# Start-up path of the fused attention and feed-forward kernel: split first weight load, smaller constant loads, first context-key normalisation moved to ScalarE, load order changed

A Trainium2 kernel in raw Bass, reviewed for correctness before it was run.

## The reference

~~~python
import numpy as np
import jax
import jax.numpy as jnp
def _softmax(x, axis=-1):
    return jax.nn.softmax(x, axis=axis)
def _gelu(x):
    return jax.nn.gelu(x, approximate=True)
def _silu(x):
    return jax.nn.silu(x)
def _sigmoid(x):
    return jax.nn.sigmoid(x)
def _layernorm(x, axis=-1, eps=1e-05):
    m = jnp.mean(x, axis=axis, keepdims=True)
    v = jnp.var(x, axis=axis, keepdims=True)
    return (x - m) / jnp.sqrt(v + eps)
def _scatter_add(tgt, idx, src, axis=0):
    return tgt.at[idx].add(src)
def _segment_sum(src, seg, n):
    return jax.ops.segment_sum(src, seg, n)
kernel_name = 'mk_flamingo_gated_d1_seqx_r8_0d9f3b'
def setup_inputs(seed: int=0):
    np.random.seed(seed)
    _w = jnp.asarray
    def _rec_inputs():
        import jax
        import jax.numpy as jnp
        _rk = jax.random.key(seed)
        x = 7.22e-05 + 1 * jax.random.normal(jax.random.fold_in(_rk, 1), (16, 64, 256), jnp.float32)
        _lenS = 64 - jax.random.randint(jax.random.fold_in(_rk, 7), (16,), 0, max(1, 64 // 4) + 1, jnp.int32)
        _lenS2 = 64 - jax.random.randint(jax.random.fold_in(_rk, 8), (16,), 0, max(1, 64 // 4) + 1, jnp.int32)
        _ctx_2048P = jax.random.normal(jax.random.fold_in(_rk, 11), (16, 16, 256), jnp.float32)
        _ctx_2048c = jax.random.dirichlet(jax.random.fold_in(_rk, 511), 0.3 * jnp.ones((16,), jnp.float32), (16, 64))
        _ctx_2048t = jnp.einsum('bsk,bkd->bsd', _ctx_2048c, _ctx_2048P)
        _ctx_2048t = _ctx_2048t * jax.lax.rsqrt(jnp.mean(jnp.square(_ctx_2048t)) + 1e-12) * 0.953939
        ctx_2048 = -0.000514642 + 1.00011 * (_ctx_2048t + 0.3 * jax.random.normal(jax.random.fold_in(_rk, 611), (16, 64, 256), jnp.float32))
        _g = jax.random.normal(jax.random.fold_in(_rk, 9001), (2, 1), jnp.float32)
        _g = jnp.sign(_g) * jnp.maximum(jnp.abs(_g), 1.0) + (_g == 0) * 1.0
        g_xattn = _g[0]
        g_ffn = _g[1]
        return (x, ctx_2048, g_xattn, g_ffn)
    x, ctx_2048, g_xattn, g_ffn = _rec_inputs()
    def _L0_xattn_setup():
        import jax, jax.numpy as jnp
        import numpy as np
        HIDDEN = 256
        NUM_HEADS = 16
        NUM_KV_HEADS = 4
        HEAD_DIM = 128
        ROPE_THETA = 10000.0
        EPS = 1e-06
        def rms_norm(x, w, eps=EPS):
            var = jnp.mean(jnp.square(x), axis=-1, keepdims=True)
            return x * jax.lax.rsqrt(var + eps) * w
        def rope_cache(L, head_dim, theta, dtype):
            inv_freq = 1.0 / theta ** (jnp.arange(0, head_dim, 2, dtype=jnp.float32) / head_dim)
            t = jnp.arange(L, dtype=jnp.float32)
            freqs = jnp.outer(t, inv_freq)
            emb = jnp.concatenate([freqs, freqs], -1)
            cos = jnp.cos(emb).astype(dtype)[None, :, None, :]
            sin = jnp.sin(emb).astype(dtype)[None, :, None, :]
            return (cos, sin)
        def rotate_half(x):
            x1, x2 = jnp.split(x, 2, axis=-1)
            return jnp.concatenate([-x2, x1], axis=-1)
        key = jax.random.key(seed)
        ks = jax.random.split(key, 10)
        B, L, T = (2, 256, 64)
        q_out = NUM_HEADS * HEAD_DIM
        kv_out = NUM_KV_HEADS * HEAD_DIM
        s = lambda fan_in: 1.0 / np.sqrt(fan_in)
        return {'x': jax.random.normal(ks[0], (B, L, HIDDEN), jnp.float32), 'h_ctx_kv': jax.random.normal(ks[1], (B, T, HIDDEN), jnp.float32), 'wq': jax.random.normal(ks[2], (HIDDEN, q_out), jnp.float32) * s(HIDDEN), 'wk': jax.random.normal(ks[3], (HIDDEN, kv_out), jnp.float32) * s(HIDDEN), 'wv': jax.random.normal(ks[4], (HIDDEN, kv_out), jnp.float32) * s(HIDDEN), 'wo': jax.random.normal(ks[5], (q_out, HIDDEN), jnp.float32) * s(q_out), 'wk_ctx': jax.random.normal(ks[6], (HIDDEN, kv_out), jnp.float32) * s(HIDDEN), 'wv_ctx': jax.random.normal(ks[7], (HIDDEN, kv_out), jnp.float32) * s(HIDDEN), 'q_norm_w': jnp.ones((HEAD_DIM,), jnp.float32), 'k_norm_w': jnp.ones((HEAD_DIM,), jnp.float32)}
    _L0_xattn_all = _L0_xattn_setup()
    _L0_xattn_in = {k: v for k, v in _L0_xattn_all.items() if k in ('wq', 'wk', 'wv', 'wo', 'wk_ctx', 'wv_ctx', 'q_norm_w', 'k_norm_w')}
    del _L0_xattn_all
    def _L0_ffn_setup():
        import jax, jax.numpy as jnp
        import numpy as np
        B, S, H, I = (1, 64, 256, 768)
        def _quantized_matmul(x, w, scale):
            wq = w.astype(jnp.float8_e4m3fn).astype(x.dtype)
            y = jnp.einsum('bsi,io->bso', x, wq)
            return y * scale
        key = jax.random.key(seed)
        ks = jax.random.split(key, 7)
        return {'x': jax.random.normal(ks[0], (B, S, H), dtype=jnp.float32), 'gate_w': jax.random.normal(ks[1], (H, I), dtype=jnp.float32) * 0.02, 'up_w': jax.random.normal(ks[2], (H, I), dtype=jnp.float32) * 0.02, 'down_w': jax.random.normal(ks[3], (I, H), dtype=jnp.float32) * 0.02, 'gate_scale': jax.random.uniform(ks[4], (I,), dtype=jnp.float32, minval=0.5, maxval=1.5), 'up_scale': jax.random.uniform(ks[5], (I,), dtype=jnp.float32, minval=0.5, maxval=1.5), 'down_scale': jax.random.uniform(ks[6], (H,), dtype=jnp.float32, minval=0.5, maxval=1.5)}
    _L0_ffn_all = _L0_ffn_setup()
    _L0_ffn_in = {k: v for k, v in _L0_ffn_all.items() if k in ('gate_w', 'up_w', 'down_w', 'gate_scale', 'up_scale', 'down_scale')}
    del _L0_ffn_all
    return {'x': x, 'ctx_2048': ctx_2048, 'g_xattn': g_xattn, 'g_ffn': g_ffn, 'L0_xattn_wq': _L0_xattn_in['wq'], 'L0_xattn_wk': _L0_xattn_in['wk'], 'L0_xattn_wv': _L0_xattn_in['wv'], 'L0_xattn_wo': _L0_xattn_in['wo'], 'L0_xattn_wk_ctx': _L0_xattn_in['wk_ctx'], 'L0_xattn_wv_ctx': _L0_xattn_in['wv_ctx'], 'L0_xattn_q_norm_w': _L0_xattn_in['q_norm_w'], 'L0_xattn_k_norm_w': _L0_xattn_in['k_norm_w'], 'L0_ffn_gate_w': _L0_ffn_in['gate_w'], 'L0_ffn_up_w': _L0_ffn_in['up_w'], 'L0_ffn_down_w': _L0_ffn_in['down_w'], 'L0_ffn_gate_scale': _L0_ffn_in['gate_scale'], 'L0_ffn_up_scale': _L0_ffn_in['up_scale'], 'L0_ffn_down_scale': _L0_ffn_in['down_scale']}
def reference(x, ctx_2048, g_xattn, g_ffn, L0_xattn_wq, L0_xattn_wk, L0_xattn_wv, L0_xattn_wo, L0_xattn_wk_ctx, L0_xattn_wv_ctx, L0_xattn_q_norm_w, L0_xattn_k_norm_w, L0_ffn_gate_w, L0_ffn_up_w, L0_ffn_down_w, L0_ffn_gate_scale, L0_ffn_up_scale, L0_ffn_down_scale):
    import jax
    import jax.numpy as jnp
    def _L0_xattn_ref(x, h_ctx_kv, wq, wk, wv, wo, wk_ctx, wv_ctx, q_norm_w, k_norm_w):
        import jax, jax.numpy as jnp
        import numpy as np
        HIDDEN = 256
        NUM_HEADS = 16
        NUM_KV_HEADS = 4
        HEAD_DIM = 128
        ROPE_THETA = 10000.0
        EPS = 1e-06
        def rms_norm(x, w, eps=EPS):
            var = jnp.mean(jnp.square(x), axis=-1, keepdims=True)
            return x * jax.lax.rsqrt(var + eps) * w
        def rope_cache(L, head_dim, theta, dtype):
            inv_freq = 1.0 / theta ** (jnp.arange(0, head_dim, 2, dtype=jnp.float32) / head_dim)
            t = jnp.arange(L, dtype=jnp.float32)
            freqs = jnp.outer(t, inv_freq)
            emb = jnp.concatenate([freqs, freqs], -1)
            cos = jnp.cos(emb).astype(dtype)[None, :, None, :]
            sin = jnp.sin(emb).astype(dtype)[None, :, None, :]
            return (cos, sin)
        def rotate_half(x):
            x1, x2 = jnp.split(x, 2, axis=-1)
            return jnp.concatenate([-x2, x1], axis=-1)
        B, L, _ = x.shape
        T = h_ctx_kv.shape[1]
        rep = NUM_HEADS // NUM_KV_HEADS
        q = (x @ wq).reshape(B, L, NUM_HEADS, HEAD_DIM)
        k = (x @ wk).reshape(B, L, NUM_KV_HEADS, HEAD_DIM)
        v = (x @ wv).reshape(B, L, NUM_KV_HEADS, HEAD_DIM)
        q = rms_norm(q, q_norm_w)
        k = rms_norm(k, k_norm_w)
        k_ctx = (h_ctx_kv @ wk_ctx).reshape(B, T, NUM_KV_HEADS, HEAD_DIM)
        v_ctx = (h_ctx_kv @ wv_ctx).reshape(B, T, NUM_KV_HEADS, HEAD_DIM)
        k_ctx = rms_norm(k_ctx, k_norm_w)
        cos, sin = rope_cache(L, HEAD_DIM, ROPE_THETA, x.dtype)
        q = q * cos + rotate_half(q) * sin
        k = k * cos + rotate_half(k) * sin
        k_full = jnp.concatenate([k_ctx, k], axis=1)
        v_full = jnp.concatenate([v_ctx, v], axis=1)
        k_full = jnp.repeat(k_full, rep, axis=2)
        v_full = jnpp_repeat = jnp.repeat(v_full, rep, axis=2)
        i = jnp.arange(L)[:, None]
        j = jnp.arange(L)[None, :]
        causal = jnp.where(j > i, -jnp.inf, 0.0).astype(x.dtype)
        mask = jnp.concatenate([jnp.zeros((L, T), x.dtype), causal], axis=1)
        scale = 1.0 / np.sqrt(HEAD_DIM)
        scores = jnp.einsum('blhd,bmhd->bhlm', q, k_full) * scale + mask
        probs = jax.nn.softmax(scores, axis=-1)
        out = jnp.einsum('bhlm,bmhd->blhd', probs, v_full)
        out = out.reshape(B, L, NUM_HEADS * HEAD_DIM)
        return out @ wo
    def _L0_ffn_ref(x, gate_w, up_w, down_w, gate_scale, up_scale, down_scale):
        import jax, jax.numpy as jnp
        import numpy as np
        B, S, H, I = (1, 64, 256, 768)
        def _quantized_matmul(x, w, scale):
            wq = w.astype(jnp.float8_e4m3fn).astype(x.dtype)
            y = jnp.einsum('bsi,io->bso', x, wq)
            return y * scale
        gate = jax.nn.silu(_quantized_matmul(x, gate_w, gate_scale))
        up = _quantized_matmul(x, up_w, up_scale)
        fuse = gate * up
        return _quantized_matmul(fuse, down_w, down_scale)
    x = x + jnp.tanh(g_xattn[0]) * _L0_xattn_ref(_layernorm(x, axis=-1), ctx_2048, L0_xattn_wq, L0_xattn_wk, L0_xattn_wv, L0_xattn_wo, L0_xattn_wk_ctx, L0_xattn_wv_ctx, L0_xattn_q_norm_w, L0_xattn_k_norm_w)
    x = x + jnp.tanh(g_ffn[0]) * _L0_ffn_ref(_layernorm(x, axis=-1), L0_ffn_gate_w, L0_ffn_up_w, L0_ffn_down_w, L0_ffn_gate_scale, L0_ffn_up_scale, L0_ffn_down_scale)
    return x
_drawn_inputs = setup_inputs
def setup_inputs(seed=0):
    import zlib
    import numpy as np
    out = dict(_drawn_inputs(seed))
    spreads = {'L0_xattn_q_norm_w': (1.0, 0.2), 'L0_xattn_k_norm_w': (1.0, 0.541)}
    factors = {'L0_ffn_gate_scale': 5.877, 'L0_ffn_up_scale': 6.804, 'L0_ffn_down_scale': 6.607}
    for name, (base, spread) in spreads.items():
        noise = np.random.default_rng([zlib.crc32(name.encode()), seed]).standard_normal(out[name].shape)
        drawn = base * np.exp(spread * noise) if base else spread * noise
        out[name] = jnp.asarray(drawn.astype(out[name].dtype))
    for name, factor in factors.items():
        out[name] = (out[name] * factor).astype(out[name].dtype)
    return out
~~~

## The kernel before

This version passed the check below.

Parts that the change does not touch are left out, as marked.

~~~python
import math
from contextlib import ExitStack
import numpy as np
import concourse.bass as bass
from concourse import mybir
BATCHES, LEN, HID = 16, 64, 256
HEADS, GROUPS, DIM = 16, 4, 128
FF = 768
P = 128
TILES = BATCHES // 2
STEPS = TILES * GROUPS
HPG = HEADS // GROUPS
GW = HPG * DIM
KC = HID // P
FC = FF // P
HALF = DIM // 2
LN_EPS = 1e-5
RMS_EPS = 1e-6
MASKED = -1e30
FF_IN_SCALE = 64.0
E4M3_MIN_NORMAL = 2.0 ** -6
E4M3_ROUNDER = 1.5 * 2.0 ** 20
E4M3_OVERFLOW = 2.0 ** 120 / 460.0 * 256.0
EXPONENT_BITS = 0x7F800000
C_COS, C_SIN, C_MASK, C_ID, C_ALL = 0, DIM, 2 * DIM, 2 * DIM + LEN, 2 * DIM + LEN + P
S_KW, S_GATES, S_GATE, S_UP, S_ALL = 0, 1, 3, 3 + FC, 3 + 2 * FC
KV_KINDS = ("k_ctx", "k_self", "v_ctx", "v_self")
CHUNKS = [("kv", 0), ("kv", 1), ("q", 0), ("kv", 2), ("kv", 3), ("q", 1), ("q", 2), ("q", 3),
          ("gate", 0), ("gate", 1), ("up", 0), ("up", 1),
          ("o", 0), ("o", 1), ("o", 2), ("o", 3), ("down", 0), ("down", 1)]
FF_CHUNKS = [c for c in CHUNKS if c[0] in ("gate", "up", "down")]
WIDE = 4
NATIVE_TILES = {"kv": (3, 3, 3, 3), "q": (2, 2, 2, 2), "o": (3, 3, 2, 2)}
SPLIT_AT = {5: [("q", 0)], 6: [("q", 1), ("kv", 0)], 8: [("q", 2), ("kv", 1)], 9: [("q", 3), ("kv", 2)], 10: [("kv", 3)],
            11: [("o", 2)], 12: [("o", 3)], 13: [("o", 0)], 14: [("o", 1)]}
HIGH_PART_AT = {3: ("q", 0), 4: ("q", 1), 5: ("kv", 0), 6: ("q", 2), 7: ("kv", 1), 8: ("q", 3), 9: ("kv", 2), 10: ("kv", 3),
                11: ("o", 2), 12: ("o", 3), 13: ("o", 0), 14: ("o", 1)}
SPLIT_ORDER = [c for at in sorted(SPLIT_AT) for c in SPLIT_AT[at]]
ROUND_AT = {0: 0, 1: 1, 2: 2, 3: 3, 4: 4, 7: 5}
NAN_AT = 4
TOKENS_SPLIT_FROM = min(NATIVE_TILES["kv"][1::2] + NATIVE_TILES["q"])
TOKENS_RAW_UNTIL = max(NATIVE_TILES["kv"][1::2] + NATIVE_TILES["q"])
CTX_SPLIT_FROM = min(NATIVE_TILES["kv"][0::2])
FF_LATE = {4 * t + 6 + n: (t, piece) for t in range(TILES) for n, piece in enumerate((0, 1, 2, None))}
SHORT_OF_VECTOR = (3, STEPS + 1)
SCALE_DOWN_AT = {STEPS - 2 - FC + c: c for c in range(FC)}
LAST_STEP = STEPS + 7
WARM_MATMULS, WARM_COLS, KEEP_WARM = 11, 384, 4
# ... lines 49 to 56 left out
def build(nc, x, ctx_in, wq, wk, wv, wo, wk_ctx, wv_ctx,
# ... lines 58 to 60 left out
    ALU, ACT, AX = mybir.AluOpType, mybir.ActivationFunctionType, mybir.AxisListType
    with ExitStack() as stack:
        def sb(name, shape, dt=f32):
            return stack.enter_context(nc.sbuf_tensor(name, shape, dt))
        def bank(name):
            return stack.enter_context(nc.psum_tensor(name, [P, 512], f32))
        def sem(name):
            return stack.enter_context(nc.semaphore(name))
        const = sb("const", [P, C_ALL])
        mask = sb("mask", [P, LEN], bf16)
        ident_bf = sb("ident_bf", [P, P], bf16)
        ident = const[:, C_ID:C_ID + P]
        minus_half = sb("minus_half", [P, HPG])
        rope = sb("rope", [P, 4, DIM])
        small = sb("small", [P, S_ALL])
        k_w_col = small[:, S_KW:S_KW + 1]
        gates = small[:, S_GATES:S_GATES + 2]
        tanh_gates = sb("tanh_gates", [P, 2])
        tanh_scale = sb("tanh_scale", [P, FC])
        fuse_scale = sb("fuse_scale", [P, FC])
        down_rows = sb("down_rows", [P, HID])
        x_sb = sb("x_sb", [P, TILES, HID])
        ctx_t = sb("ctx_t", [P, 2, KC, P])
        xn = sb("xn", [P, HID])
        stage = sb("stage", [P, len(FF_CHUNKS), FF])
        with nc.sbuf_tensor("kv_raw", [P, 4, KC, GW], f32) as kv_raw, \
                nc.sbuf_tensor("q_raw", [P, GROUPS, KC, GW], f32) as q_raw, \
                nc.sbuf_tensor("o_raw", [P, GROUPS, HPG, HID], f32) as o_raw:
# ... lines 89 to 118 left out
        ot_lo = sb("ot_lo", [P, HPG, P], f32r)
        squares = sb("squares", [P, HPG, DIM], bf16)
        ssq = sb("ssq", [P, HPG])
        ssq_eps = sb("ssq_eps", [P, HPG])
        q_scale = sb("q_scale", [P, 2, 4])
        row_max = sb("row_max", [P, 4])
        exp_bias = sb("exp_bias", [P, 4])
        row_sum = sb("row_sum", [P, 4])
        row_inv = sb("row_inv", [P, 4])
        k_ssq = sb("k_ssq", [P, HPG])
        k_var = sb("k_var", [P, HPG])
        k_inv = sb("k_inv", [P, HPG])
        ln_stats = sb("ln_stats", [P, 6])
        ln_mean = sb("ln_mean", [P, 2])
        ln_var = sb("ln_var", [P, 1])
        ln_inv = sb("ln_inv", [P, 1])
        x2_stats = sb("x2_stats", [P, 6])
        x2_mean = sb("x2_mean", [P, 2])
        x2_var = sb("x2_var", [P, 1])
# ... lines 138 to 143 left out
        fuse_lo = sb("fuse_lo", [P, FC, P], f32r)
        down_y = fuse[:, :, :].rearrange("p a n -> p (a n)")
        ps_t, ps_q, ps_s, ps_o, ps_f, ps_k, ps_y, ps_p = (
            bank(n) for n in ("ps_transposed", "ps_q", "ps_scores", "ps_attn", "ps_ff", "ps_kv", "ps_y", "ps_probs"))
        UP_BANK = (ps_o, ps_p, ps_y)
        ident_in, const_in, rows_in, small_in, down_rows_in, x0_in, x1_in, x_in = (
            sem(n) for n in ("ident_in", "const_in", "rows_in", "small_in", "down_rows_in", "x0_in", "x1_in", "x_in"))
        ctx_in_sem = [sem(f"ctx_in_{i}") for i in range(2)]
        chunk_in = [sem(f"chunk_in_{i}") for i in range(len(CHUNKS))]
        out_done = sem("out_done")
        half_set = sem("half_set")
        tables_ready = sem("tables_ready")
        gates_ready = sem("gates_ready")
        scales_ready = sem("scales_ready")
        w_hi_ready, w_lo_ready = sem("w_hi_ready"), sem("w_lo_ready")
        quant_exp, quant_round, quant_sum, quant_diff, quant_nan, quant_done = (
            sem(n) for n in ("quant_exp", "quant_round", "quant_sum", "quant_diff", "quant_nan", "quant_done"))
        quant_ready, peak_ready, bad_ready, nan_spread, ones_set = (
            sem(n) for n in ("quant_ready", "peak_ready", "bad_ready", "nan_spread", "ones_set"))
# ... lines 163 to 200 left out
        def at_step(u, k):
            return step(u, k) if isinstance(u, int) else None
        def kv_bank(u, m, j):
            return (ps_k, ps_f, ps_o, ps_p)[j] if first_tile(u, m) else ps_k
        def ff_bank(u, m, piece):
# ... lines 206 to 220 left out
        def last_tile(u, m):
            return isinstance(u, int) and tile(u, m) == TILES - 1
        def four(ap):
            return ap[:, :].rearrange("p (h d) -> p h d", h=4)
        def rotated(ap):
# ... lines 226 to 242 left out
        def _(sp):
# ... lines 244 to 247 left out
            ff_parts = {"gate": gate_w, "up": up_w, "down": down_w}
            def load_chunk(n):
                kind, i = CHUNKS[n]
                if kind == "kv":
                    sp.dma_start(raw_chunk(kind, i), kv_parts[i]).then_inc(chunk_in[n], 16)
                elif kind == "q":
                    sp.dma_start(raw_chunk(kind, i), wq[i]).then_inc(chunk_in[n], 16)
                elif kind == "o":
                    sp.dma_start(raw_chunk(kind, i), wo[i]).then_inc(chunk_in[n], 16)
                else:
                    sp.dma_start(staged(n), ff_parts[kind][i]).then_inc(chunk_in[n], 16)
            def load_context(t):
                if t >= 2:
                    if native("kv", 0, t - 2):
                        sp.wait_ge(kv_made["k_ctx"], t - 1)
                    if native("kv", 2, t - 2):
                        sp.wait_ge(kv_made["v_ctx"], t - 1)
                    if t - 2 >= CTX_SPLIT_FROM:
                        sp.wait_ge(ctx_lo_ready, context_split(t - 2))
                sp.dma_start(ctx_t[:, t % 2, :, :].rearrange("p c n -> p (c n)"), ctx_cols[:, t, :])\
                  .then_inc(ctx_in_sem[t % 2], 16)
            def store_tile(t):
                sp.wait_ge(result_ready, t + 1)
                sp.dma_start(out_rows[:, t, :], x_sb[:, t, :]).then_inc(out_done, 16)
            sp.dma_start(x_sb[:, 0, :], x_rows[:, 0, :]).then_inc(x0_in, 16)
            sp.dma_start(const[:, C_ID:C_ID + P], constants[:, C_ID:C_ID + P]).then_inc(ident_in, 16)
            load_context(0)
            for n in range(2):
                load_chunk(n)
            sp.dma_start(rope[:, :, :].rearrange("p a n -> p (a n)"),
                         norm_rows.rearrange("(a n) -> a n", a=1).broadcast_to([P, 4 * DIM])).then_inc(rows_in, 16)
            sp.dma_start(const[:, 0:C_ID], constants[:, 0:C_ID]).then_inc(const_in, 16)
            load_chunk(2)
            sp.dma_start(small[:, :], columns).then_inc(small_in, 16)
            for n in range(3, 5):
                load_chunk(n)
            sp.dma_start(x_sb[:, 1, :], x_rows[:, 1, :]).then_inc(x1_in, 16)
            load_context(1)
            for n in range(5, len(CHUNKS)):
                if n == CHUNKS.index(("o", 0)):
                    sp.dma_start(x_sb[:, 2:TILES, :], x_rows[:, 2:TILES, :]).then_inc(x_in, 16)
                load_chunk(n)
            sp.dma_start(down_rows[:, :], down_scale.rearrange("(a n) -> a n", a=1).broadcast_to([P, HID]))\
# ... lines 291 to 295 left out
            for t in range(TILES - 4, TILES):
                store_tile(t)
            sp.wait_ge(out_done, 16 * TILES)
        @block.tensor
        def _(pe):
# ... lines 301 to 304 left out
            def low_passes(dst, lhs, rhs):
                for i in range(KC):
                    last = nc.tensor.matmul(dst, lhs(1, i), rhs(0, i), start=False, stop=(i == KC - 1))
                return last
            def one_pass(dst, lhs, weights):
                for i in range(KC):
                    last = nc.tensor.matmul(dst, lhs(i), weights[:, i, :], start=(i == 0), stop=(i == KC - 1))
                return last
            def weights_ready(kind, i, t):
                if t == 0:
                    pe.wait_ge(chunk_in[CHUNKS.index((kind, i))], 16)
                if t == NATIVE_TILES[kind][i]:
                    pe.wait_ge(w_lo_ready, SPLIT_ORDER.index((kind, i)) + 1)
# ... lines 318 to 351 left out
            def turn_context_keys(u, k):
                m, j = divmod(k, GROUPS)
                if j == 1 and is_tile(u, m + 1):
                    pe.wait_ge(kc_ready, tile(u, m + 1) + 1)
                    turn(ps_t, [kn[:, h, :] for h in range(GROUPS)]).then_inc(kc_turned, 1)
            def warm_up():
                pe.wait_ge(ones_set, 1)
                for i in range(WARM_MATMULS):
                    nc.tensor.matmul(ps_y[:, 0:WARM_COLS], ones_bf[:, 0:P], ones_bf[:, :], start=(i == 0),
                                     stop=(i == WARM_MATMULS - 1))
            def first_projections():
                pe.wait_ge(xn_ready, 1)
                pe.wait_ge(ident_in, 16)
                turn(ps_t, [xn[:, i * P:(i + 1) * P] for i in range(KC)]).then_inc(xc_turned, 1)
                for i in range(KEEP_WARM):
                    nc.tensor.matmul(ps_y[:, 0:2 * P], ones_bf[:, 0:P], ones_bf[:, 0:2 * P], start=(i == 0),
                                     stop=(i == KEEP_WARM - 1))
                keys_values(0, -4)
                keys_values(0, -3)
                weights_ready("q", 0, 0)
                one_pass(ps_q[:, :], lambda i: xt_raw[:, 0, i, :], q_raw[:, 0]).then_inc(q_made, 1)
                pe.wait_ge(kc_ready, 1)
                turn(ps_t, [kn_first[:, h, :] for h in range(GROUPS)]).then_inc(kc_turned, 1)
                keys_values(0, -2)
                pe.wait_ge(ks_ready, 1)
                pe.wait_ge(kc_stored, 1)
                turn(ps_t, [kn[:, h, :] for h in range(GROUPS)]).then_inc(ks_turned, 1)
# ... lines 379 to 405 left out
            def feed_forward(u, slot):
# ... lines 407 to 433 left out
                if piece is None:
# ... lines 435 to 439 left out
                    else:
                        pe.wait_ge(down_weighted, FC)
                    for c in range(FC):
                        if last_tile(u, ff_m):
# ... lines 444 to 452 left out
                    last.then_inc(down_made, 1)
            def keys_values(u, k):
                m, j = divmod(k, GROUPS)
                par, nxt = m % 2, (m + 1) % 2
# ... lines 457 to 598 left out
        def _(act):
# ... lines 600 to 663 left out
            def one_step(u, k):
# ... lines 665 to 678 left out
                if is_step(u, k) and at_step(u, k) != 0:
                    act.wait_ge(q_turned, step(u, k) + 1)
                    nc.scalar.activation(qt[:, :, :, :], ps_t[:, :].rearrange("p (h r l) -> p r h l", h=HPG, r=2),
                                         ACT.Copy).then_inc(qt_ready, 1)
                if j == 1 and is_tile(u, m + 1):
                    t1 = tile(u, m + 1)
                    act.wait_ge(kv_made["k_ctx"], t1 + 1)
                    if is_step(u, k):
                        act.wait_ge(q_squared, step(u, k) + 1)
                    if is_tile(u, m):
                        act.wait_ge(ks_var_ready, t1)
                    square_heads(kv_bank(u, m + 1, 0), k_ssq).then_inc(kc_squared, 1)
                slot = FF_LATE.get(k - 1)
                if slot and not last_tile(u, slot[0]) and at_step(u, k) != STEPS + 1:
# ... lines 693 to 699 left out
                if j == 2 and is_tile(u, m + 1):
                    t1 = tile(u, m + 1)
                    act.wait_ge(ks_roped, t1 + 1)
                    act.wait_ge(kc_var_ready, t1 + 1)
                    act.wait_ge(q_squared if is_step(u, k + 1) else kc_squared,
                                step(u, k + 1) + 1 if is_step(u, k + 1) else t1 + 1)
                    square_heads(kv_bank(u, m + 1, 1), k_ssq).then_inc(ks_squared, 1)
                if j == 0 and is_tile(u, m + 1):
                    act.wait_ge(xc_turned, tile(u, m + 1) + 1)
# ... lines 709 to 723 left out
                if is_step(u, k - 1):
                    act.wait_ge(probs_turned, step(u, k - 1) + 1)
                    nc.scalar.activation(pt[:, :], ps_p[:, :], ACT.Copy).then_inc(pt_ready, 1)
                slot = FF_LATE.get(k)
                if slot and last_tile(u, slot[0]):
# ... lines 729 to 734 left out
                if j == 1 and is_tile(u, m + 1):
                    act.wait_ge(kc_turned, tile(u, m + 1) + 1)
                    nc.scalar.activation(kt[:, nxt, :, 2:0:-1, :],
                                         ps_t[:, :].rearrange("p (g c m) -> p g c m", g=GROUPS, c=2), ACT.Copy,
                                         scale=k_w_col).then_inc(kc_stored, 1)
                if is_step(u, k):
                    act.wait_ge(bias_ready, step(u, k) + 1)
# ... lines 742 to 748 left out
                if j == 3 and is_tile(u, m + 2) and m + 2 >= CTX_SPLIT_FROM:
                    act.wait_ge(ctx_in_sem[par], 16 * ((m + 2) // 2 + 1))
                    if is_tile(u, m):
                        act.wait_ge(kv_made["v_ctx"], tile(u, m) + 1)
                    nc.scalar.activation(xt[0][:, par, KC:2 * KC, :], ctx_t[:, par, :, :], ACT.Copy)\
                        .then_inc(ctx_hi_ready, 1)
            def first_keys():
                act.wait_ge(xc_turned, 1)
                nc.scalar.activation(xt_raw[:, 0, :, :].rearrange("p c n -> p (c n)"), ps_t[:, 0:HID], ACT.Copy)\
                    .then_inc(xt_raw_ready, 1)
                act.wait_ge(kv_made["k_ctx"], 1)
                square_heads(kv_bank(0, 0, 0), k_ssq).then_inc(kc_squared, 1)
                act.wait_ge(kv_made["k_self"], 1)
                act.wait_ge(kc_squared, 1)
                act.wait_ge(kc_var_ready, 1)
                square_heads(kv_bank(0, 0, 1), k_ssq).then_inc(ks_squared, 1)
                act.wait_ge(small_in, 16)
                act.wait_ge(kc_turned, 1)
                nc.scalar.activation(kt[:, 0, :, 2:0:-1, :],
                                     ps_t[:, :].rearrange("p (g c m) -> p g c m", g=GROUPS, c=2), ACT.Copy,
                                     scale=k_w_col).then_inc(kc_stored, 1)
                nc.scalar.activation(tanh_gates[:, :], gates, ACT.Tanh).then_inc(gates_ready, 1)
                act.wait_ge(q_sin_ready, 1)
                act.wait_ge(ks_squared, 1)
                square_heads(ps_q, ssq).then_inc(q_squared, 1)
                act.wait_ge(ks_turned, 1)
# ... lines 775 to 778 left out
                nc.scalar.activation(qt[:, :, :, :], ps_y[:, :].rearrange("p (h r l) -> p r h l", h=HPG, r=2),
                                     ACT.Copy).then_inc(qt_ready, 1)
                copy_values(0, -1)
            first_keys()
            run_steps(act, one_step)
        @block.vector
        def _(dve):
            def as_f32(ap):
                return ap.bitcast(f32)
            def split_weights(u, k):
                for kind, i in SPLIT_AT.get(at_step(u, k), ()):
                    dve.wait_ge(w_hi_ready, SPLIT_ORDER.index((kind, i)) + 1)
                    tiles = NATIVE_TILES[kind][i]
                    if kind == "kv":
                        dve.wait_ge(kv_made[KV_KINDS[i]], tiles)
                    elif kind == "q":
                        dve.wait_ge(q_made, (tiles - 1) * GROUPS + i + 1)
# ... lines 796 to 801 left out
            def rounding_constant(i):
                n = CHUNKS.index(FF_CHUNKS[i])
                dve.wait_ge(chunk_in[n], 16)
                if i > WIDE:
                    dve.wait_ge(quant_done, i)
# ... lines 807 to 815 left out
            def round_weights(i):
# ... lines 817 to 819 left out
                nc.vector.tensor_tensor(staged(n), staged(n), quant_m[:, :], ALU.subtract)\
                    .then_inc(quant_diff if kind == "down" else quant_ready, 1)
            def out_of_range(i):
                n = CHUNKS.index(FF_CHUNKS[i])
# ... lines 824 to 828 left out
                else:
                    dve.wait_ge(quant_ready, i + 1)
                    nc.vector.tensor_reduce(ff_peak[:, i:i + 1], staged(n), AX.X,
                                            ALU.max, apply_absolute_value=True).then_inc(peak_ready, 1)
                if i == WIDE - 1:
                    dve.wait_ge(peak_ready, WIDE)
                    nc.vector.tensor_scalar(ff_bad[:, :], ff_peak[:, :], E4M3_OVERFLOW, 0.0, ALU.mult, ALU.mult)\
                        .then_inc(bad_ready, 1)
            def rope_table(n):
                dve.wait_ge(const_in, 16)
                dve.wait_ge(rows_in, 16)
                col = C_COS if n % 2 == 0 else C_SIN
                nc.vector.tensor_tensor(rope[:, n, :], const[:, col:col + DIM], rope[:, n, :], ALU.mult)\
                    .then_inc(tables_ready, 1)
            def mask_tables():
                nc.vector.tensor_copy(mask[:, :], const[:, C_MASK:C_MASK + LEN]).then_inc(tables_ready, 1)
                dve.wait_ge(ident_in, 16)
                nc.vector.tensor_copy(ident_bf[:, :], ident).then_inc(tables_ready, 1)
            def scales():
                dve.wait_ge(small_in, 16)
                nc.vector.tensor_scalar(tanh_scale[:, :], small[:, S_GATE:S_GATE + FC], 0.5 / FF_IN_SCALE, None, ALU.mult)\
                    .then_inc(scales_ready, 1)
                nc.vector.scalar_tensor_tensor(fuse_scale[:, :], small[:, S_GATE:S_GATE + FC], 0.5 / FF_IN_SCALE ** 2,
                                               small[:, S_UP:S_UP + FC], ALU.mult, ALU.mult).then_inc(scales_ready, 1)
            def down_row_scale():
                dve.wait_ge(gates_ready, 1)
# ... lines 855 to 925 left out
            def one_step(u, k):
# ... lines 927 to 977 left out
                if j == 2 and is_tile(u, m + 1):
                    dve.wait_ge(ks_squared, tile(u, m + 1) + 1)
                    dve.wait_ge(kc_inv_ready, tile(u, m + 1) + 1)
                    nc.vector.tensor_scalar(k_var[:, :], k_ssq[:, :], 1.0 / DIM, RMS_EPS, ALU.mult, ALU.add)\
                        .then_inc(ks_var_ready, 1)
                if at_step(u, k) in SHORT_OF_VECTOR:
                    attention_low(u, k)
                if is_step(u, k):
                    dve.wait_ge(scores_made, step(u, k) + 1)
                    nc.vector.tensor_reduce(row_max[:, :], four(ps_s), AX.X, ALU.max).then_inc(max_ready, 1)
                    dve.wait_ge(max_ready, step(u, k) + 1)
                    dve.wait_ge(q_scale_ready, step(u, k) + 1)
# ... lines 990 to 1012 left out
                if j == 2 and is_tile(u, m + 2):
                    nc.vector.bn_aggr(ln_mean[:, :], ln_stats[:, :]).then_inc(ln_averaged, 1)
                    dve.wait_ge(ln_averaged, ln_count)
                    if is_tile(u, m + 1):
                        dve.wait_ge(ln_inv_ready, ln_count - 1)
                    nc.vector.tensor_scalar(ln_var[:, :], ln_mean[:, 1:2], LN_EPS, None, ALU.add).then_inc(ln_var_ready, 1)
                if j == 1 and is_tile(u, m - 1):
                    nc.vector.bn_aggr(x2_mean[:, :], x2_stats[:, :]).then_inc(x2_averaged, 1)
# ... lines 1021 to 1043 left out
            def normalize(t):
                dve.wait_ge(x0_in if t == 0 else x1_in, 16)
                nc.vector.bn_stats(ln_stats[:, :], x_sb[:, t, :]).then_inc(ln_counted, 1)
                dve.wait_ge(ln_counted, t + 1)
                nc.vector.bn_aggr(ln_mean[:, :], ln_stats[:, :]).then_inc(ln_averaged, 1)
                dve.wait_ge(ln_averaged, t + 1)
                if t:
                    dve.wait_ge(ln_inv_ready, t)
                nc.vector.tensor_scalar(ln_var[:, :], ln_mean[:, 1:2], LN_EPS, None, ALU.add).then_inc(ln_var_ready, 1)
                dve.wait_ge(ln_inv_ready, t + 1)
                if t:
                    dve.wait_ge(xc_turned, t)
                nc.vector.tensor_scalar(xn[:, :], x_sb[:, t, :], ln_mean[:, 0:1], ln_inv[:, 0:1],
                                        ALU.subtract, ALU.mult).then_inc(xn_ready, 1)
            def first_keys_and_queries():
                by_head = k_inv[:, :].unsqueeze(2).broadcast_to([P, HPG, DIM])
                dve.wait_ge(kc_squared, 1)
                nc.vector.tensor_scalar(k_var[:, :], k_ssq[:, :], 1.0 / DIM, RMS_EPS, ALU.mult, ALU.add)\
                    .then_inc(kc_var_ready, 1)
                for n in (2, 3, 0, 1):
                    rope_table(n)
                dve.wait_ge(kc_inv_ready, 1)
                nc.vector.tensor_tensor(kn_first[:, :, :], four(kv_bank(0, 0, 0)), by_head, ALU.mult).then_inc(kc_ready, 1)
                dve.wait_ge(ks_squared, 1)
                nc.vector.tensor_scalar(k_var[:, :], k_ssq[:, :], 1.0 / DIM, RMS_EPS, ALU.mult, ALU.add)\
                    .then_inc(ks_var_ready, 1)
                dve.wait_ge(tables_ready, 4)
                nc.vector.tensor_tensor(k_cos[:, :, :], four(kv_bank(0, 0, 1)), over_heads(rope[:, 2, :]), ALU.mult)
                nc.vector.tensor_tensor(halves(k_sin[:, :, :]), rotated(four(kv_bank(0, 0, 1))),
                                        halves(over_heads(rope[:, 3, :])), ALU.mult).then_inc(ks_roped, 1)
                dve.wait_ge(q_made, 1)
                nc.vector.tensor_tensor(q_rot[:, :, :], four(ps_q), over_heads(rope[:, 0, :]), ALU.mult)\
                    .then_inc(q_cos_ready, 1)
                nc.vector.tensor_tensor(halves(q_sin[:, :, :]), rotated(four(ps_q)), halves(over_heads(rope[:, 1, :])),
                                        ALU.mult).then_inc(q_sin_ready, 1)
                dve.wait_ge(ks_added, 1)
                dve.wait_ge(ks_inv_ready, 1)
                nc.vector.tensor_tensor(kn[:, :, :], k_cos[:, :, :], by_head, ALU.mult).then_inc(ks_ready, 1)
                dve.wait_ge(q_sin_ready, 1)
                nc.vector.tensor_tensor(q_rot[:, :, :], q_rot[:, :, :], q_sin[:, :, :], ALU.add).then_inc(q_rot_ready, 1)
# ... lines 1084 to 1087 left out
            dve.wait_ge(q_squared, 1)
            nc.vector.tensor_scalar(ssq_eps[:, :], ssq[:, :], DIM * RMS_EPS, None, ALU.add).then_inc(ssq_moved, 1)
            scales()
            run_steps(dve, one_step)
        @block.gpsimd
        def _(pool):
            def inverse_root(dst, src):
                return nc.gpsimd.tensor_tensor(dst, src, minus_half[:, 0:src.shape[1]], ALU.pow)
            def fuse_rest(u, slot):
# ... lines 1097 to 1099 left out
                if piece is not None and not last_tile(u, ff_m):
                    count = tile(u, ff_m) * 3 + piece + 1
                    hi = fuse_hi[:, 2 * piece:2 * piece + 2, :]
                    pool.wait_ge(fuse_hi_ready, count)
                    nc.gpsimd.tensor_tensor(fuse_lo[:, 2 * piece:2 * piece + 2, :], fuse_part(u, ff_m, piece), hi.bitcast(f32),
                                            ALU.subtract).then_inc(fuse_lo_ready, 1)
                if piece is None and not last_tile(u, ff_m):
                    pool.wait_ge(down_scaled, tile(u, ff_m) + 1)
                    nc.gpsimd.tensor_tensor(x_tile(u, ff_m), down_y, x_tile(u, ff_m), ALU.add)\
                        .then_inc(result_ready, 1)
            def quantize_store(i):
                kind, c = FF_CHUNKS[i]
                pool.wait_ge(quant_nan, c + 1)
                nc.gpsimd.tensor_tensor(w_down[:, c * (FC // 2):(c + 1) * (FC // 2), :].rearrange("p c n -> p (c n)"),
                                        staged(CHUNKS.index(FF_CHUNKS[i])), quant_m[:, :], ALU.add)\
                    .then_inc(quant_done, 1)
            def one_step(u, k):
                m, j = divmod(k, GROUPS)
                if j == 1 and is_tile(u, m + 1):
                    t1 = tile(u, m + 1)
                    pool.wait_ge(kc_var_ready, t1 + 1)
                    if is_tile(u, m):
                        pool.wait_ge(ks_ready, t1)
                    inverse_root(k_inv[:, :], k_var[:, :]).then_inc(kc_inv_ready, 1)
                fuse_rest(u, FF_LATE.get(k - 1))
                if j == 2 and is_tile(u, m + 1):
                    t1 = tile(u, m + 1)
                    pool.wait_ge(ks_roped, t1 + 1)
                    nc.gpsimd.tensor_tensor(k_cos[:, :, :], k_cos[:, :, :], k_sin[:, :, :], ALU.add)\
                        .then_inc(ks_added, 1)
                if is_step(u, k + 1):
                    pool.wait_ge(q_sin_ready, step(u, k + 1) + 1)
                    nc.gpsimd.tensor_tensor(q_rot[:, :, :], q_rot[:, :, :], q_sin[:, :, :], ALU.add)\
                        .then_inc(q_rot_ready, 1)
                if ROUND_AT.get(k - 1, 0) >= WIDE:
                    quantize_store(ROUND_AT[k - 1])
                if j == 2 and is_tile(u, m + 1):
                    t1 = tile(u, m + 1)
                    pool.wait_ge(ks_var_ready, t1 + 1)
                    pool.wait_ge(kc_ready, t1 + 1)
                    inverse_root(k_inv[:, :], k_var[:, :]).then_inc(ks_inv_ready, 1)
                    pool.wait_ge(ks_added, t1 + 1)
                    pool.wait_ge(ks_inv_ready, t1 + 1)
                    nc.gpsimd.tensor_tensor(kn[:, :, :], k_cos[:, :, :],
                                            k_inv[:, :].unsqueeze(2).broadcast_to([P, HPG, DIM]), ALU.mult)\
                        .then_inc(ks_ready, 1)
                if is_step(u, k + 1):
                    pool.wait_ge(ssq_moved, step(u, k + 1) + 1)
                    if is_step(u, k - 1):
                        pool.wait_ge(exp_ready, step(u, k - 1) + 1)
                    inverse_root(q_scale[:, (k + 1) % 2, :], ssq_eps[:, :]).then_inc(q_scale_ready, 1)
                if j == 2 and is_tile(u, m + 2):
                    pool.wait_ge(ln_var_ready, tile(u, m + 2) + 1)
                    if is_tile(u, m + 1):
                        pool.wait_ge(xn_ready, tile(u, m + 1) + 1)
                    inverse_root(ln_inv[:, :], ln_var[:, :]).then_inc(ln_inv_ready, 1)
                if j == 1 and is_tile(u, m - 1):
                    pool.wait_ge(x2_var_ready, tile(u, m - 1) + 1)
                    if is_tile(u, m - 2):
                        pool.wait_ge(x2_ready, tile(u, m - 2) + 1)
                    inverse_root(x2_inv[:, :], x2_var[:, :]).then_inc(x2_inv_ready, 1)
                if is_step(u, k):
                    pool.wait_ge(inv_ready, step(u, k) + 1)
                    nc.gpsimd.tensor_tensor(probs[:, :, :], probs[:, :, :],
                                            row_inv[:, :].unsqueeze(2).broadcast_to([P, 4, P]), ALU.mult).then_inc(probs_ready, 1)
            def first_roots():
                pool.wait_ge(half_set, 1)
                pool.wait_ge(ln_var_ready, 1)
                inverse_root(ln_inv[:, :], ln_var[:, :]).then_inc(ln_inv_ready, 1)
                pool.wait_ge(kc_var_ready, 1)
                inverse_root(k_inv[:, :], k_var[:, :]).then_inc(kc_inv_ready, 1)
                pool.wait_ge(ks_var_ready, 1)
                pool.wait_ge(kc_ready, 1)
                inverse_root(k_inv[:, :], k_var[:, :]).then_inc(ks_inv_ready, 1)
                pool.wait_ge(ks_roped, 1)
                nc.gpsimd.tensor_tensor(k_cos[:, :, :], k_cos[:, :, :], k_sin[:, :, :], ALU.add).then_inc(ks_added, 1)
                pool.wait_ge(ln_var_ready, 2)
                pool.wait_ge(xn_ready, 1)
                inverse_root(ln_inv[:, :], ln_var[:, :]).then_inc(ln_inv_ready, 1)
                pool.wait_ge(ssq_moved, 1)
                inverse_root(q_scale[:, 0, :], ssq_eps[:, :]).then_inc(q_scale_ready, 1)
            nc.gpsimd.memset(ones_bf[:, :], 1.0).then_inc(ones_set, 1)
            nc.gpsimd.memset(minus_half[:, :], -0.5).then_inc(half_set, 1)
            first_roots()
            run_steps(pool, one_step)
_INS = ["x", "ctx", "wq", "wk", "wv", "wo", "wk_ctx", "wv_ctx", "gate_w", "up_w", "down_w", "down_scale",
        "norm_rows", "columns", "constants"]
def laid_out(inputs):
    given = {name: np.asarray(a, dtype=np.float32) for name, a in inputs.items()}
    attn, ffn = (lambda n: given["L0_xattn_" + n]), (lambda n: given["L0_ffn_" + n])
    def by_partition(w):
        return w.reshape(KC, P, GW).transpose(1, 0, 2).reshape(P, KC * GW)
    def swapped(w):
        return np.concatenate([w[HALF:], w[:HALF]])
    columns = np.zeros((P, S_ALL), np.float32)
    columns[:, S_KW] = attn("k_norm_w")
    columns[:, S_GATES] = given["g_xattn"][0]
    columns[:, S_GATES + 1] = given["g_ffn"][0]
    columns[:, S_GATE:S_GATE + FC] = ffn("gate_scale").reshape(FC, P).T
    columns[:, S_UP:S_UP + FC] = ffn("up_scale").reshape(FC, P).T
    q_w, k_w = attn("q_norm_w"), attn("k_norm_w")
    return {
        "x": given["x"].reshape(TILES, 2, LEN, HID)[:, ::-1].reshape(TILES * P, HID),
        "ctx": given["ctx_2048"].reshape(TILES, P, KC, P).transpose(3, 0, 2, 1).reshape(P, TILES * KC * P),
        "wq": attn("wq").reshape(KC, P, GROUPS, GW).transpose(2, 1, 0, 3).reshape(GROUPS, P, KC * GW),
        "wk": by_partition(attn("wk")), "wv": by_partition(attn("wv")),
        "wo": attn("wo").reshape(GROUPS, HPG, P, HID).transpose(0, 2, 1, 3).reshape(GROUPS, P, HPG * HID),
        "wk_ctx": by_partition(attn("wk_ctx")), "wv_ctx": by_partition(attn("wv_ctx")),
        "gate_w": ffn("gate_w").reshape(KC, P, FF), "up_w": ffn("up_w").reshape(KC, P, FF),
        "down_w": ffn("down_w").reshape(2, FC // 2, P, HID).transpose(0, 2, 1, 3).reshape(2, P, FC // 2 * HID),
        "down_scale": ffn("down_scale"),
        "norm_rows": np.concatenate([q_w, swapped(q_w), k_w, swapped(k_w)]),
        "columns": columns, "constants": shape_constants(),
    }
def shape_constants():
    inv_freq = (1.0 / 10000.0 ** (np.arange(0, DIM, 2, dtype=np.float32) / DIM)).astype(np.float32)
    angles = np.outer(np.arange(LEN, dtype=np.float32), inv_freq)
    angles = np.concatenate([angles, angles], -1)
    sign = np.where(np.arange(DIM) < HALF, -1.0, 1.0).astype(np.float32)
    table = np.zeros((P, C_ALL), np.float32)
    table[:, C_COS:C_COS + DIM] = np.tile(np.cos(angles), (2, 1))
    table[:, C_SIN:C_SIN + DIM] = np.tile(np.sin(angles) * sign, (2, 1))
    late = np.arange(LEN)[None, :] > np.arange(LEN)[:, None]
    table[:, C_MASK:C_MASK + LEN] = np.tile(np.where(late, MASKED, 0.0), (2, 1))
    table[:, C_ID:C_ID + P] = np.eye(P)
    return table
def kernel(**inputs):
    import concourse.bacc as bacc
    from concourse.bass_utils import run_bass_kernel_spmd
    nc = bacc.Bacc("TRN2", target_bir_lowering=False, num_devices=1)
    arrays, args = {}, []
    given = laid_out(inputs)
    for name, a in ((name, np.ascontiguousarray(given[name])) for name in _INS):
        arrays[f"in_{name}_dram"] = a
        args.append(nc.dram_tensor(f"in_{name}_dram", a.shape, mybir.dt.from_np(a.dtype), kind="ExternalInput").ap())
    args.append(nc.dram_tensor("out_0_dram", (TILES * P, HID), mybir.dt.float32, kind="ExternalOutput").ap())
# ... lines 1236 to 1240 left out
~~~

## The change

The change shortens the time before the first attention step. The first key weight arrives as two transfers, so its first matmul can start on half of it. The norm weights are loaded once and their halves swapped by access pattern on VectorE, and the causal mask travels with the small column table. ScalarE normalises the first context keys, and a separate `own_inv` lets GpSimd compute the self-key inverse root without waiting for them. One feed-forward chunk is also loaded before the last query weight.

~~~diff
--- before.py
+++ after.py
@@ -21,13 +21,13 @@
 E4M3_MIN_NORMAL = 2.0 ** -6
 E4M3_ROUNDER = 1.5 * 2.0 ** 20
 E4M3_OVERFLOW = 2.0 ** 120 / 460.0 * 256.0
 EXPONENT_BITS = 0x7F800000
-C_COS, C_SIN, C_MASK, C_ID, C_ALL = 0, DIM, 2 * DIM, 2 * DIM + LEN, 2 * DIM + LEN + P
-S_KW, S_GATES, S_GATE, S_UP, S_ALL = 0, 1, 3, 3 + FC, 3 + 2 * FC
+C_COS, C_SIN, C_ID, C_ALL = 0, DIM, 2 * DIM, 2 * DIM + P
+S_KW, S_GATES, S_GATE, S_UP, S_MASK, S_ALL = 0, 1, 3, 3 + FC, 3 + 2 * FC, 3 + 2 * FC + LEN
 KV_KINDS = ("k_ctx", "k_self", "v_ctx", "v_self")
-CHUNKS = [("kv", 0), ("kv", 1), ("q", 0), ("kv", 2), ("kv", 3), ("q", 1), ("q", 2), ("q", 3),
-          ("gate", 0), ("gate", 1), ("up", 0), ("up", 1),
+CHUNKS = [("kv", 0), ("kv", 1), ("q", 0), ("kv", 2), ("kv", 3), ("q", 1), ("q", 2), ("gate", 0),
+          ("q", 3), ("gate", 1), ("up", 0), ("up", 1),
           ("o", 0), ("o", 1), ("o", 2), ("o", 3), ("down", 0), ("down", 1)]
 FF_CHUNKS = [c for c in CHUNKS if c[0] in ("gate", "up", "down")]
 WIDE = 4
 NATIVE_TILES = {"kv": (3, 3, 3, 3), "q": (2, 2, 2, 2), "o": (3, 3, 2, 2)}
@@ -70,8 +70,9 @@
         mask = sb("mask", [P, LEN], bf16)
         ident_bf = sb("ident_bf", [P, P], bf16)
         ident = const[:, C_ID:C_ID + P]
         minus_half = sb("minus_half", [P, HPG])
+        norm_w = sb("norm_w", [P, 2, DIM])
         rope = sb("rope", [P, 4, DIM])
         small = sb("small", [P, S_ALL])
         k_w_col = small[:, S_KW:S_KW + 1]
         gates = small[:, S_GATES:S_GATES + 2]
@@ -124,8 +125,9 @@
         row_max = sb("row_max", [P, 4])
         exp_bias = sb("exp_bias", [P, 4])
         row_sum = sb("row_sum", [P, 4])
         row_inv = sb("row_inv", [P, 4])
+        own_inv = sb("own_inv", [P, HPG])
         k_ssq = sb("k_ssq", [P, HPG])
         k_var = sb("k_var", [P, HPG])
         k_inv = sb("k_inv", [P, HPG])
         ln_stats = sb("ln_stats", [P, 6])
@@ -149,8 +151,9 @@
         ident_in, const_in, rows_in, small_in, down_rows_in, x0_in, x1_in, x_in = (
             sem(n) for n in ("ident_in", "const_in", "rows_in", "small_in", "down_rows_in", "x0_in", "x1_in", "x_in"))
         ctx_in_sem = [sem(f"ctx_in_{i}") for i in range(2)]
         chunk_in = [sem(f"chunk_in_{i}") for i in range(len(CHUNKS))]
+        first_half_in = sem("first_half_in")
         out_done = sem("out_done")
         half_set = sem("half_set")
         tables_ready = sem("tables_ready")
         gates_ready = sem("gates_ready")
@@ -271,12 +274,13 @@
                 sp.dma_start(out_rows[:, t, :], x_sb[:, t, :]).then_inc(out_done, 16)
             sp.dma_start(x_sb[:, 0, :], x_rows[:, 0, :]).then_inc(x0_in, 16)
             sp.dma_start(const[:, C_ID:C_ID + P], constants[:, C_ID:C_ID + P]).then_inc(ident_in, 16)
             load_context(0)
-            for n in range(2):
-                load_chunk(n)
-            sp.dma_start(rope[:, :, :].rearrange("p a n -> p (a n)"),
-                         norm_rows.rearrange("(a n) -> a n", a=1).broadcast_to([P, 4 * DIM])).then_inc(rows_in, 16)
+            sp.dma_start(kv_raw[:, 0, 0, :], wk_ctx[:, 0:GW]).then_inc(first_half_in, 16)
+            sp.dma_start(kv_raw[:, 0, 1, :], wk_ctx[:, GW:2 * GW]).then_inc(chunk_in[0], 16)
+            load_chunk(1)
+            sp.dma_start(norm_w[:, :, :].rearrange("p a n -> p (a n)"),
+                         norm_rows.rearrange("(a n) -> a n", a=1).broadcast_to([P, 2 * DIM])).then_inc(rows_in, 16)
             sp.dma_start(const[:, 0:C_ID], constants[:, 0:C_ID]).then_inc(const_in, 16)
             load_chunk(2)
             sp.dma_start(small[:, :], columns).then_inc(small_in, 16)
             for n in range(3, 5):
@@ -365,9 +369,14 @@
                 turn(ps_t, [xn[:, i * P:(i + 1) * P] for i in range(KC)]).then_inc(xc_turned, 1)
                 for i in range(KEEP_WARM):
                     nc.tensor.matmul(ps_y[:, 0:2 * P], ones_bf[:, 0:P], ones_bf[:, 0:2 * P], start=(i == 0),
                                      stop=(i == KEEP_WARM - 1))
-                keys_values(0, -4)
+                pe.wait_ge(ctx_in_sem[0], 16)
+                pe.wait_ge(first_half_in, 16)
+                nc.tensor.matmul(kv_bank(0, 0, 0)[:, :], ctx_t[:, 0, 0, :], kv_raw[:, 0, 0, :], start=True, stop=False)
+                weights_ready("kv", 0, 0)
+                nc.tensor.matmul(kv_bank(0, 0, 0)[:, :], ctx_t[:, 0, 1, :], kv_raw[:, 0, 1, :], start=False, stop=True)\
+                    .then_inc(kv_made["k_ctx"], 1)
                 keys_values(0, -3)
                 weights_ready("q", 0, 0)
                 one_pass(ps_q[:, :], lambda i: xt_raw[:, 0, i, :], q_raw[:, 0]).then_inc(q_made, 1)
                 pe.wait_ge(kc_ready, 1)
@@ -761,8 +770,13 @@
                 act.wait_ge(kv_made["k_self"], 1)
                 act.wait_ge(kc_squared, 1)
                 act.wait_ge(kc_var_ready, 1)
                 square_heads(kv_bank(0, 0, 1), k_ssq).then_inc(ks_squared, 1)
+                act.wait_ge(kc_inv_ready, 1)
+                for h in range(GROUPS):
+                    last = nc.scalar.activation(kn_first[:, h, :], four(kv_bank(0, 0, 0))[:, h, :], ACT.Copy,
+                                                scale=k_inv[:, h:h + 1])
+                last.then_inc(kc_ready, 1)
                 act.wait_ge(small_in, 16)
                 act.wait_ge(kc_turned, 1)
                 nc.scalar.activation(kt[:, 0, :, 2:0:-1, :],
                                      ps_t[:, :].rearrange("p (g c m) -> p g c m", g=GROUPS, c=2), ACT.Copy,
@@ -837,12 +851,15 @@
             def rope_table(n):
                 dve.wait_ge(const_in, 16)
                 dve.wait_ge(rows_in, 16)
                 col = C_COS if n % 2 == 0 else C_SIN
-                nc.vector.tensor_tensor(rope[:, n, :], const[:, col:col + DIM], rope[:, n, :], ALU.mult)\
-                    .then_inc(tables_ready, 1)
+                weights = norm_w[:, n // 2, :].rearrange("p (f j) -> p f j", f=2)
+                nc.vector.tensor_tensor(rope[:, n, :].rearrange("p (f j) -> p f j", f=2),
+                                        const[:, col:col + DIM].rearrange("p (f j) -> p f j", f=2),
+                                        weights if n % 2 == 0 else weights[:, ::-1, :], ALU.mult).then_inc(tables_ready, 1)
             def mask_tables():
-                nc.vector.tensor_copy(mask[:, :], const[:, C_MASK:C_MASK + LEN]).then_inc(tables_ready, 1)
+                dve.wait_ge(small_in, 16)
+                nc.vector.tensor_copy(mask[:, :], small[:, S_MASK:S_MASK + LEN]).then_inc(tables_ready, 1)
                 dve.wait_ge(ident_in, 16)
                 nc.vector.tensor_copy(ident_bf[:, :], ident).then_inc(tables_ready, 1)
             def scales():
                 dve.wait_ge(small_in, 16)
@@ -1055,17 +1072,16 @@
                     dve.wait_ge(xc_turned, t)
                 nc.vector.tensor_scalar(xn[:, :], x_sb[:, t, :], ln_mean[:, 0:1], ln_inv[:, 0:1],
                                         ALU.subtract, ALU.mult).then_inc(xn_ready, 1)
             def first_keys_and_queries():
-                by_head = k_inv[:, :].unsqueeze(2).broadcast_to([P, HPG, DIM])
+                by_head = own_inv[:, :].unsqueeze(2).broadcast_to([P, HPG, DIM])
                 dve.wait_ge(kc_squared, 1)
                 nc.vector.tensor_scalar(k_var[:, :], k_ssq[:, :], 1.0 / DIM, RMS_EPS, ALU.mult, ALU.add)\
                     .then_inc(kc_var_ready, 1)
                 for n in (2, 3, 0, 1):
                     rope_table(n)
+                dve.wait_ge(ks_squared, 1)
                 dve.wait_ge(kc_inv_ready, 1)
-                nc.vector.tensor_tensor(kn_first[:, :, :], four(kv_bank(0, 0, 0)), by_head, ALU.mult).then_inc(kc_ready, 1)
-                dve.wait_ge(ks_squared, 1)
                 nc.vector.tensor_scalar(k_var[:, :], k_ssq[:, :], 1.0 / DIM, RMS_EPS, ALU.mult, ALU.add)\
                     .then_inc(ks_var_ready, 1)
                 dve.wait_ge(tables_ready, 4)
                 nc.vector.tensor_tensor(k_cos[:, :, :], four(kv_bank(0, 0, 1)), over_heads(rope[:, 2, :]), ALU.mult)
@@ -1168,10 +1184,9 @@
                 inverse_root(ln_inv[:, :], ln_var[:, :]).then_inc(ln_inv_ready, 1)
                 pool.wait_ge(kc_var_ready, 1)
                 inverse_root(k_inv[:, :], k_var[:, :]).then_inc(kc_inv_ready, 1)
                 pool.wait_ge(ks_var_ready, 1)
-                pool.wait_ge(kc_ready, 1)
-                inverse_root(k_inv[:, :], k_var[:, :]).then_inc(ks_inv_ready, 1)
+                inverse_root(own_inv[:, :], k_var[:, :]).then_inc(ks_inv_ready, 1)
                 pool.wait_ge(ks_roped, 1)
                 nc.gpsimd.tensor_tensor(k_cos[:, :, :], k_cos[:, :, :], k_sin[:, :, :], ALU.add).then_inc(ks_added, 1)
                 pool.wait_ge(ln_var_ready, 2)
                 pool.wait_ge(xn_ready, 1)
@@ -1188,17 +1203,16 @@
     given = {name: np.asarray(a, dtype=np.float32) for name, a in inputs.items()}
     attn, ffn = (lambda n: given["L0_xattn_" + n]), (lambda n: given["L0_ffn_" + n])
     def by_partition(w):
         return w.reshape(KC, P, GW).transpose(1, 0, 2).reshape(P, KC * GW)
-    def swapped(w):
-        return np.concatenate([w[HALF:], w[:HALF]])
     columns = np.zeros((P, S_ALL), np.float32)
     columns[:, S_KW] = attn("k_norm_w")
     columns[:, S_GATES] = given["g_xattn"][0]
     columns[:, S_GATES + 1] = given["g_ffn"][0]
     columns[:, S_GATE:S_GATE + FC] = ffn("gate_scale").reshape(FC, P).T
     columns[:, S_UP:S_UP + FC] = ffn("up_scale").reshape(FC, P).T
-    q_w, k_w = attn("q_norm_w"), attn("k_norm_w")
+    late = np.arange(LEN)[None, :] > np.arange(LEN)[:, None]
+    columns[:, S_MASK:S_MASK + LEN] = np.tile(np.where(late, MASKED, 0.0), (2, 1))
     return {
         "x": given["x"].reshape(TILES, 2, LEN, HID)[:, ::-1].reshape(TILES * P, HID),
         "ctx": given["ctx_2048"].reshape(TILES, P, KC, P).transpose(3, 0, 2, 1).reshape(P, TILES * KC * P),
         "wq": attn("wq").reshape(KC, P, GROUPS, GW).transpose(2, 1, 0, 3).reshape(GROUPS, P, KC * GW),
@@ -1207,9 +1221,9 @@
         "wk_ctx": by_partition(attn("wk_ctx")), "wv_ctx": by_partition(attn("wv_ctx")),
         "gate_w": ffn("gate_w").reshape(KC, P, FF), "up_w": ffn("up_w").reshape(KC, P, FF),
         "down_w": ffn("down_w").reshape(2, FC // 2, P, HID).transpose(0, 2, 1, 3).reshape(2, P, FC // 2 * HID),
         "down_scale": ffn("down_scale"),
-        "norm_rows": np.concatenate([q_w, swapped(q_w), k_w, swapped(k_w)]),
+        "norm_rows": np.concatenate([attn("q_norm_w"), attn("k_norm_w")]),
         "columns": columns, "constants": shape_constants(),
     }
 def shape_constants():
     inv_freq = (1.0 / 10000.0 ** (np.arange(0, DIM, 2, dtype=np.float32) / DIM)).astype(np.float32)
@@ -1218,10 +1232,8 @@
     sign = np.where(np.arange(DIM) < HALF, -1.0, 1.0).astype(np.float32)
     table = np.zeros((P, C_ALL), np.float32)
     table[:, C_COS:C_COS + DIM] = np.tile(np.cos(angles), (2, 1))
     table[:, C_SIN:C_SIN + DIM] = np.tile(np.sin(angles) * sign, (2, 1))
-    late = np.arange(LEN)[None, :] > np.arange(LEN)[:, None]
-    table[:, C_MASK:C_MASK + LEN] = np.tile(np.where(late, MASKED, 0.0), (2, 1))
     table[:, C_ID:C_ID + P] = np.eye(P)
     return table
 def kernel(**inputs):
     import concourse.bacc as bacc
~~~

## The check

The check is the build for the chip, then a run in the instruction-level simulator with its race detector on. The run must end, and the outputs must be finite and agree with the reference within bounds. The ways it can end:

A. it passes
B. a data race: two accesses to the same memory (SBUF, PSUM or DRAM) that nothing orders, a PSUM bank conflict among them
C. a semaphore race: a wait that different increments can meet, or an increment or clear that is not ordered with a wait and can change what the wait sees
D. deadlock or hang: instructions wait on each other for ever, whether the build finds the cycle, the simulator stops, or the run times out
E. NaN or inf turns up in an output or on the way
F. wrong values: finite, but they differ from the reference by more than the check allows
G. a read of memory that was never written or still holds another tile's data, or an access out of bounds
H. the build refuses the kernel: no space, an operand or instruction that the hardware rules do not allow, or a check of the builder such as low-precision accumulation
I. the chip stops the program with an error

## The review, before the run

**Split load of `kv_raw[:, 0]`.** Two DMAs now fill it, one counted on `first_half_in` and one on `chunk_in[0]`, each adding 16 once. PE waits `pe.wait_ge(first_half_in, 16)` before the first matmul and `weights_ready("kv", 0, 0)` before the second. `by_partition` puts KC block 0 in columns `0:GW` and block 1 in `GW:2*GW`, so the halves match. The start/stop flags form one group in `ps_k`, with no other matmul between.

Later readers of this weight (high part at step 5, in-place split at step 6) may wait only on `chunk_in[0]`, which only the second half's DMA now raises. They are still ordered. `kv_made["k_ctx"]` rises only after PE passed both waits, ScalarE waits for it in `first_keys`, and VectorE and GpSimd follow through `kc_squared` and `kc_var_ready`.

**`kn_first` on ScalarE.** It reads `ps_k` after its own square pass and after `act.wait_ge(kc_inv_ready, 1)`. VectorE no longer touches `ps_k` here; it reads `ps_f`, another bank, after `ks_squared`. PE waits `kc_ready` at 1 before transposing, so its next write of `ps_k` is also ordered. The increment sits on the last of four in-order activations, the same pattern as `k_cos`/`k_sin`.

**`kc_ready` with two producers.** ScalarE gives the first count. Tile 1's count requires a second `kc_squared`, which ScalarE issues later in its program, so no wait can be met by the wrong increment. Pool's wait for `t1 + 1 = 2` is still reached. `ks_ready` already mixed VectorE and GpSimd.

**`k_inv` reuse.** This deserves the closest look, because `pool.wait_ge(kc_ready, 1)` was removed. The self-key root now goes to `own_inv`, so the next write of `k_inv` is tile 1's. It waits `kc_var_ready >= 2`, which follows the second `kc_squared`, which follows the four ScalarE reads. That is ordered.

**`k_var`, `k_ssq`, `own_inv`.** VectorE still waits `kc_inv_ready` before overwriting `k_var`. ScalarE still waits `kc_var_ready` before overwriting `k_ssq`. `own_inv` is written once and read after `ks_inv_ready`.

**Deadlock.** ScalarE's new wait depends on GpSimd's k_inv root, which depends on `kc_var_ready` and so on `kc_squared`, earlier in ScalarE's order. VectorE waits `ks_squared` before `kc_inv_ready`; ScalarE issues `ks_squared` before it needs anything further from VectorE. PE's `k_self` matmul precedes its `kc_ready` wait. SP has no blocking wait before `small`. No cycle.

**Rope tables.** `n // 2` selects q for 0, 1 and k for 2, 3, matching `[q_norm_w, k_norm_w]`. Reversing the two halves for odd `n` equals the removed `swapped`. The sign remains in the sine table. `tables_ready` still gets four, then two. Negative steps already occur in `kt[:, nxt, :, 2:0:-1, :]`.

**Mask.** `S_ALL` is 3 + 12 + 64 = 79, and the mask occupies 15 to 78. `mask_tables` waits `small_in`. `const[:, 0:C_ID]` is 256 columns on both sides.

**Chunk order.** `FF_CHUNKS` keeps its order, and the shown uses find chunks by `CHUNKS.index`. A fixed offset in `staged` could not have worked before, since the down chunks sat at 16 and 17 with six slots. `x_in` still loads at index 12.

**Space and rules.** SBUF grows by about 1 KiB per partition, and there is one more semaphore. ScalarE Copy with a `[P, 1]` scale is already used for `k_w_col`. Numerically the same products are formed.

The place that deserves the least trust is the removed GpSimd guard on `k_inv`, together with parts not shown: where `kn_first` is allocated, and any further wait inside `keys_values(0, -4)`, which is now written out by hand. PE's wait on `ctx_in_sem[0]` is kept, so later v_ctx matmuls remain covered.

A 90%, B 4%, C 1%, D 1%, E 0.5%, F 1.5%, G 0.5%, H 1%, I 0.5%

Forecast: A

## The result

The version passed the check. It also gave the right result on a Trainium2 chip.

## Which parts matter

Each of these was run through the same check:

- the change without its part at lines 369 to 765 (from `keys_values(0, -4)`) of the kernel before: deadlocked ("DeadlockException: Deadlock detected! / simulate(): machine quiescent with 23 timeline(s) still parked — deadlock: /   core 0 I-147: parked on DeviceAcquire { device: Engine { engine: PE, component: WAIT_STAGE }, role: OTHER, parts: DeviceParts { mask: 65535, mode: 0 } }")

## Why

**The first `kc_ready` count decides whether the start-up ends.** VectorE's `nc.vector.tensor_tensor(kn_first[:, :, :], ...)` with its increment is gone from `first_keys_and_queries`. ScalarE's four activations and `last.then_inc(kc_ready, 1)` replace it. The run with the part at lines 369 to 765 left out removed that producer and deadlocked, with a parked PE timeline in the message.

The shown code explains this:
- PE reaches `pe.wait_ge(kc_ready, 1)` in `first_projections` and increments `kc_turned` only after it.
- ScalarE waits `act.wait_ge(kc_turned, 1)` in `first_keys`, ahead of its `q_squared` increment.
- VectorE waits `dve.wait_ge(q_squared, 1)` before `run_steps`, so no later step of VectorE can supply the missing count.
- GpSimd ends `first_roots` on `ssq_moved`, which VectorE gives only after `q_squared`.

The message does not say which line I-147 is. The part left out also held the handwritten first projection, so the run does not separate the two.

**With the part in place there is no cycle.** ScalarE's `act.wait_ge(kc_inv_ready, 1)` needs GpSimd's first root of `k_inv`. That root needs `kc_var_ready`, which VectorE gives after `kc_squared`, earlier in ScalarE's own order. VectorE's moved `dve.wait_ge(ks_squared, 1)` is met by the `square_heads` call just before ScalarE's new wait. Placing the four activations after `act.wait_ge(kc_turned, 1)` would close a loop, since PE turns the keys only after `kc_ready`. Not run.

**`k_inv` may lose its guard because the second root goes elsewhere.** GpSimd no longer waits `kc_ready` and writes `own_inv` instead. Had it still written `k_inv`, it could have replaced the scale while ScalarE was reading it. Had `by_head` stayed on `k_inv`, the self keys would have been scaled by the context keys' root. Neither was run.

The next write of `k_inv` comes in `one_step`, after GpSimd has passed `pool.wait_ge(ssq_moved, 1)`. That count follows `q_squared`, then `kc_turned`, then `kc_ready`, which the last of ScalarE's four reads raises.

**`k_var` and `k_ssq` keep their orders.** VectorE still waits `kc_inv_ready` before the second write of `k_var`. It waits `ks_inv_ready` before `kn`, so GpSimd's read is finished before any later write. ScalarE still waits `kc_var_ready` before it overwrites `k_ssq`.

**The bank `ps_k` has one reader at a time.** For the first tile `kv_bank` gives `ps_k`, `ps_f`, `ps_o`, `ps_p`. ScalarE reads `ps_k` while VectorE reads `ps_f`, the latter only after `ks_squared`. PE passes `kc_ready` before it can write `ps_k` for another tile.

**The split load has a semaphore for each half.** PE waits `first_half_in` and then `chunk_in[0]`, each raised once by 16. The Trainium skill's "DMA: Bandwidth & Descriptors" warns that two transfers in flight on one semaphore can satisfy a wait before the first has fully landed. One shared semaphore with a wait for 16 would have had that fault; not run. VectorE's later split of the weight waits `dve.wait_ge(kv_made[KV_KINDS[i]], tiles)`, with `tiles` 3, so it follows PE's use of both halves.

**The tables hold the same numbers.** `n // 2` picks q for 0 and 1 and k for 2 and 3. `weights[:, ::-1, :]` swaps the halves as `swapped` did, and the sign remains in the sine table. The mask occupies columns 15 to 78 of 79 in `small`, and `mask_tables` now waits `small_in`. Without that wait the copy would not have been ordered by its own code.

The evidence does not settle whether each smaller edit is needed, nor how much time the change saves.

## On a chip

A simulator pass leaves open what the real timing of the two half transfers and of the ScalarE and VectorE reads of different PSUM banks does on a chip; here the chip run also gave the right result. The code's separate semaphores and separate banks support that, and the Trainium skill's "PSUM — Partial Sum Buffer" says different banks may be accessed at once. Whether the start-up became faster rests on nothing shown.

## The review in hindsight

The forecast was right. The deciding steps were following the moved `kc_ready` producer ("ScalarE gives the first count") and checking that ScalarE's new wait depends on ScalarE itself only through work earlier in its own order. The run with the part left out agrees with the first of these, because without ScalarE's increment the start-up cannot proceed.

The `k_inv` argument was sound but leaned on code that is not printed. It rested on `kc_var_ready >= 2` following the second `kc_squared`, and that part of VectorE's step code is left out. Another chain closes it: `kc_ready`, `kc_turned`, `q_squared`, `ssq_moved`, and then GpSimd's last wait in `first_roots`. Every link of it is printed.

## What to carry to other kernels

When an operation moves from one engine to another, move its semaphore increment with it and find every waiter on the first count. The deadlocked run, read with the printed waits, shows that a missing first count can stop the whole start-up. When a guard on a small shared buffer is dropped, check that the later writer has a new buffer, that every reader of that writer's value was switched to it, and that a chain of waits still protects the old one. When one load becomes two and a reader starts on one half alone, give each half its own semaphore, and check that every reader of the whole is ordered after both, by its own waits or through a chain.
